# FFN phase: the b2 add and the final residual sum move from the Pool engine to the Vector engine

A Trainium2 kernel in raw Bass, reviewed for correctness before it was run.

## The reference

~~~python
import numpy as np
import jax
import jax.numpy as jnp
def _softmax(x, axis=-1):
    return jax.nn.softmax(x, axis=axis)
def _gelu(x):
    return jax.nn.gelu(x, approximate=True)
def _silu(x):
    return jax.nn.silu(x)
def _sigmoid(x):
    return jax.nn.sigmoid(x)
def _layernorm(x, axis=-1, eps=1e-05):
    m = jnp.mean(x, axis=axis, keepdims=True)
    v = jnp.var(x, axis=axis, keepdims=True)
    return (x - m) / jnp.sqrt(v + eps)
def _scatter_add(tgt, idx, src, axis=0):
    return tgt.at[idx].add(src)
def _segment_sum(src, seg, n):
    return jax.ops.segment_sum(src, seg, n)
kernel_name = 'mk_metaformer_d1_conv_nhwc768_r4_41262d'
def setup_inputs(seed: int=0):
    np.random.seed(seed)
    _w = jnp.asarray
    def _rec_inputs():
        import jax
        import jax.numpy as jnp
        _gk = jax.random.key(seed)
        x = -0.0005963 + 1.001 * jax.random.normal(jax.random.fold_in(_gk, 1), (4, 32, 32, 192), jnp.float32)
        return x
    x = _rec_inputs()
    def _L0_conv_setup():
        import jax, jax.numpy as jnp
        import numpy as np
        B, H, W, C = (4, 32, 32, 192)
        NH = 12
        HD = C // NH
        def _get_rel_pos(q_size, k_size, rel_pos):
            q_coords = jnp.arange(q_size)[:, None] * max(k_size / q_size, 1.0)
            k_coords = jnp.arange(k_size)[None, :] * max(q_size / k_size, 1.0)
            rel = (q_coords - k_coords + (k_size - 1) * max(q_size / k_size, 1.0)).astype(jnp.int32)
            return rel_pos[rel]
        key = jax.random.key(seed)
        ks = jax.random.split(key, 12)
        s = 1.0 / np.sqrt(C)
        return {'hidden_states': jax.random.normal(ks[0], (B, H, W, C), jnp.float32), 'Wq': jax.random.normal(ks[1], (C, C), jnp.float32) * s, 'bq': jax.random.normal(ks[2], (C,), jnp.float32) * 0.02, 'Wk': jax.random.normal(ks[3], (C, C), jnp.float32) * s, 'bk': jax.random.normal(ks[4], (C,), jnp.float32) * 0.02, 'Wv': jax.random.normal(ks[5], (C, C), jnp.float32) * s, 'bv': jax.random.normal(ks[6], (C,), jnp.float32) * 0.02, 'Wp': jax.random.normal(ks[7], (C, C), jnp.float32) * s, 'bp': jax.random.normal(ks[8], (C,), jnp.float32) * 0.02, 'rel_h': jax.random.normal(ks[9], (2 * H - 1, HD), jnp.float32) * 0.02, 'rel_w': jax.random.normal(ks[10], (2 * W - 1, HD), jnp.float32) * 0.02}
    _L0_conv_all = _L0_conv_setup()
    _L0_conv_in = {k: v for k, v in _L0_conv_all.items() if k in ('Wq', 'bq', 'Wk', 'bk', 'Wv', 'bv', 'Wp', 'bp', 'rel_h', 'rel_w')}
    del _L0_conv_all
    def _L0_ffn_setup():
        import jax, jax.numpy as jnp
        import numpy as np
        QN, QP = (-8, 7)
        def round_pass(x):
            return x + jax.lax.stop_gradient(jnp.round(x) - x)
        def _quant_act(x, alpha_a):
            a = alpha_a.mean()
            return round_pass(jnp.clip(x / a, QN, QP))
        def _quant_w(w, alpha_w):
            return round_pass(jnp.clip(w / alpha_w[:, None], QN, QP))
        key = jax.random.key(seed)
        ks = jax.random.split(key, 9)
        B, S, D, H = (16, 256, 192, 768)
        def unif(k, shape):
            return jax.random.uniform(k, shape, jnp.float32, 0.02, 0.1)
        return {'x0': jax.random.normal(ks[0], (B, S, D), jnp.float32), 'w1': jax.random.normal(ks[1], (H, D), jnp.float32) * 0.02, 'b1': jax.random.normal(ks[2], (H,), jnp.float32) * 0.02, 'alpha_w1': unif(ks[3], (H,)), 'alpha_a1': unif(ks[4], (D,)), 'w2': jax.random.normal(ks[5], (D, H), jnp.float32) * 0.02, 'b2': jax.random.normal(ks[6], (D,), jnp.float32) * 0.02, 'alpha_w2': unif(ks[7], (D,)), 'alpha_a2': unif(ks[8], (H,))}
    _L0_ffn_all = _L0_ffn_setup()
    _L0_ffn_in = {k: v for k, v in _L0_ffn_all.items() if k in ('w1', 'b1', 'alpha_w1', 'alpha_a1', 'w2', 'b2', 'alpha_w2', 'alpha_a2')}
    del _L0_ffn_all
    return {'x': x, 'L0_conv_Wq': _L0_conv_in['Wq'], 'L0_conv_bq': _L0_conv_in['bq'], 'L0_conv_Wk': _L0_conv_in['Wk'], 'L0_conv_bk': _L0_conv_in['bk'], 'L0_conv_Wv': _L0_conv_in['Wv'], 'L0_conv_bv': _L0_conv_in['bv'], 'L0_conv_Wp': _L0_conv_in['Wp'], 'L0_conv_bp': _L0_conv_in['bp'], 'L0_conv_rel_h': _L0_conv_in['rel_h'], 'L0_conv_rel_w': _L0_conv_in['rel_w'], 'L0_ffn_w1': _L0_ffn_in['w1'], 'L0_ffn_b1': _L0_ffn_in['b1'], 'L0_ffn_alpha_w1': _L0_ffn_in['alpha_w1'], 'L0_ffn_alpha_a1': _L0_ffn_in['alpha_a1'], 'L0_ffn_w2': _L0_ffn_in['w2'], 'L0_ffn_b2': _L0_ffn_in['b2'], 'L0_ffn_alpha_w2': _L0_ffn_in['alpha_w2'], 'L0_ffn_alpha_a2': _L0_ffn_in['alpha_a2']}
def reference(x, L0_conv_Wq, L0_conv_bq, L0_conv_Wk, L0_conv_bk, L0_conv_Wv, L0_conv_bv, L0_conv_Wp, L0_conv_bp, L0_conv_rel_h, L0_conv_rel_w, L0_ffn_w1, L0_ffn_b1, L0_ffn_alpha_w1, L0_ffn_alpha_a1, L0_ffn_w2, L0_ffn_b2, L0_ffn_alpha_w2, L0_ffn_alpha_a2):
    import jax
    import jax.numpy as jnp
    def _L0_conv_ref(hidden_states, Wq, bq, Wk, bk, Wv, bv, Wp, bp, rel_h, rel_w):
        import jax, jax.numpy as jnp
        import numpy as np
        B, H, W, C = (4, 32, 32, 192)
        NH = 12
        HD = C // NH
        def _get_rel_pos(q_size, k_size, rel_pos):
            q_coords = jnp.arange(q_size)[:, None] * max(k_size / q_size, 1.0)
            k_coords = jnp.arange(k_size)[None, :] * max(q_size / k_size, 1.0)
            rel = (q_coords - k_coords + (k_size - 1) * max(q_size / k_size, 1.0)).astype(jnp.int32)
            return rel_pos[rel]
        b, h, w, c = hidden_states.shape
        hw = h * w
        x = hidden_states.reshape(b, hw, c)
        def heads(t):
            return t.reshape(b, hw, NH, HD).transpose(0, 2, 1, 3).reshape(b * NH, hw, HD)
        q = heads(x @ Wq + bq)
        k = heads(x @ Wk + bk)
        v = heads(x @ Wv + bv)
        attn = jnp.einsum('bqd,bkd->bqk', q, k) / np.sqrt(HD)
        Rh = _get_rel_pos(h, h, rel_h)
        Rw = _get_rel_pos(w, w, rel_w)
        rq = q.reshape(b * NH, h, w, HD)
        rel_bias_h = jnp.einsum('bhwc,hkc->bhwk', rq, Rh)
        rel_bias_w = jnp.einsum('bhwc,wkc->bhwk', rq, Rw)
        attn = (attn.reshape(b * NH, h, w, h, w) + rel_bias_h[:, :, :, :, None] + rel_bias_w[:, :, :, None, :]).reshape(b * NH, hw, hw)
        attn = jax.nn.softmax(attn, axis=-1)
        out = jnp.einsum('bqk,bkd->bqd', attn, v)
        out = out.reshape(b, NH, h, w, HD).transpose(0, 2, 3, 1, 4).reshape(b, h, w, c)
        return out @ Wp + bp
    def _L0_ffn_ref(x0, w1, b1, alpha_w1, alpha_a1, w2, b2, alpha_w2, alpha_a2):
        import jax, jax.numpy as jnp
        import numpy as np
        QN, QP = (-8, 7)
        def round_pass(x):
            return x + jax.lax.stop_gradient(jnp.round(x) - x)
        def _quant_act(x, alpha_a):
            a = alpha_a.mean()
            return round_pass(jnp.clip(x / a, QN, QP))
        def _quant_w(w, alpha_w):
            return round_pass(jnp.clip(w / alpha_w[:, None], QN, QP))
        xq = _quant_act(x0, alpha_a1)
        wq1 = _quant_w(w1, alpha_w1)
        x1 = jnp.einsum('bsd,hd->bsh', xq, wq1)
        x1 = x1 * alpha_w1 * alpha_a1.mean() + b1
        x1 = jax.nn.gelu(x1, approximate=False)
        x1 = jnp.clip(x1, -10.0, 10.0)
        hq = _quant_act(x1, alpha_a2)
        wq2 = _quant_w(w2, alpha_w2)
        x2 = jnp.einsum('bsh,dh->bsd', hq, wq2)
        x2 = x2 * alpha_w2 * alpha_a2.mean() + b2
        return x2
    def _gn(v, G=32, eps=1e-05):
        B_, H_, W_, C_ = v.shape
        g = v.reshape(B_, H_, W_, G, C_ // G)
        m = jnp.mean(g, axis=(1, 2, 4), keepdims=True)
        s = jnp.var(g, axis=(1, 2, 4), keepdims=True)
        return ((g - m) / jnp.sqrt(s + eps)).reshape(v.shape)
    def _ln_c(v, eps=1e-06):
        m = jnp.mean(v, axis=-1, keepdims=True)
        s = jnp.var(v, axis=-1, keepdims=True)
        return (v - m) / jnp.sqrt(s + eps)
    def _ln_t(v, eps=1e-05):
        m = jnp.mean(v, axis=-1, keepdims=True)
        s = jnp.var(v, axis=-1, keepdims=True)
        return (v - m) / jnp.sqrt(s + eps)
    def _to_tokens(v):
        B_, H_, W_, C_ = v.shape
        return v.reshape(B_, H_ * W_, C_)
    def _from_tokens(t, like):
        return t.reshape(like.shape)
    x = x + _L0_conv_ref(_ln_c(x), L0_conv_Wq, L0_conv_bq, L0_conv_Wk, L0_conv_bk, L0_conv_Wv, L0_conv_bv, L0_conv_Wp, L0_conv_bp, L0_conv_rel_h, L0_conv_rel_w)
    t = _to_tokens(x)
    t = t + _L0_ffn_ref(_ln_t(t), L0_ffn_w1, L0_ffn_b1, L0_ffn_alpha_w1, L0_ffn_alpha_a1, L0_ffn_w2, L0_ffn_b2, L0_ffn_alpha_w2, L0_ffn_alpha_a2)
    x = _from_tokens(t, x)
    return x
_drawn_inputs = setup_inputs
def setup_inputs(seed=0):
    import zlib
    import numpy as np
    out = dict(_drawn_inputs(seed))
    spreads = {}
    factors = {'L0_conv_bq': 23.13,
     'L0_conv_bk': 200.0,
     'L0_conv_rel_h': 8.0,
     'L0_conv_rel_w': 8.0,
     'L0_ffn_b1': 44.136,
     'L0_ffn_alpha_w1': 21.672,
     'L0_ffn_b2': 2.737,
     'L0_ffn_alpha_w2': 22.84,
     'L0_ffn_alpha_a2': 200.0,
     'L0_conv_bp': 2.695,
     'L0_ffn_w1': 8.0,
     'L0_ffn_w2': 8.0}
    for name, (base, spread) in spreads.items():
        noise = np.random.default_rng([zlib.crc32(name.encode()), seed]).standard_normal(out[name].shape)
        drawn = base * np.exp(spread * noise) if base else spread * noise
        out[name] = jnp.asarray(drawn.astype(out[name].dtype))
    for name, factor in factors.items():
        out[name] = (out[name] * factor).astype(out[name].dtype)
    return out
~~~

## The kernel before

This version passed the check below.

Parts that the change does not touch are left out, as marked.

~~~python
from contextlib import ExitStack
import concourse.bass as bass
from concourse import mybir
F32 = mybir.dt.float32
F16 = mybir.dt.float16
BF16 = mybir.dt.bfloat16
ALU = mybir.AluOpType
ACT = mybir.ActivationFunctionType
AX_X = mybir.AxisListType.X
P = 128
BATCH, GRID, C = 4, 32, 192
SEQ = GRID * GRID
TOKENS = BATCH * SEQ
NH = 12
HD = C // NH
QUAD = 4
NQUAD = NH // QUAD
QC = QUAD * HD
UNITS = BATCH * NQUAD
REL = 2 * GRID - 1
HALF = C // 2
GROUP = 512
TILES = GROUP // P
GROUPS = TOKENS // GROUP
HID = 768
HT = HID // P
KT = SEQ // P
SLOT = 32
PER = 8
CHUNKS = GRID // PER
BLK = GRID // 2
MAGIC = 1.5 * 2.0 ** 23
QN, QP = -8.0, 7.0
# ... lines 34 to 36 left out
class Group:
    def __init__(self, it, s):
        self.it, self.s, self.n = it, s, it * 2 + s
        self.first = isinstance(it, int) and self.n == 0
# ... lines 41 to 43 left out
FIRST, LAST = Group(0, 0), Group(GROUPS // 2 - 1, 1)
# ... lines 45 to 47 left out
class Phase:
# ... lines 49 to 55 left out
    def sb(self, name, shape, dt):
        return self.stack.enter_context(self.nc.sbuf_tensor(f"{self.name}_{name}", shape, dt))
    def ps(self, name, shape, dt):
        return self.stack.enter_context(self.nc.psum_tensor(f"{self.name}_{name}", shape, dt))
    def sem(self, name):
        return self.stack.enter_context(self.nc.semaphore(f"{self.name}_{name}"))
# ... lines 62 to 73 left out
class Operands(Keep):
    VARIANTS = 5
    TILE_ORDER = (2, 3, 4, 5, 6, 7, 0, 1)
    VARIANT_OF = (3, 4, 0, 0, 1, 1, 2, 2)
    SEGMENTS = ((3, 0, P), (4, P, P), (0, 2 * P, 2 * P), (1, 4 * P, 2 * P), (2, 6 * P, 2 * P))
    A_AT, MAX_ROW, B_AT = 4 * HD, 4 * HD + 2 * BLK, 4 * HD + 2 * BLK + 2
    N_LOADS = 4 + 4 + 1 + 2 * (4 + 5)
    N_HOT = 5
# ... lines 82 to 133 left out
    def load_hot(self, sp, hot_a, hot_b, ones):
# ... lines 135 to 138 left out
        for at, hot, n in rows:
            sp.dma_start(self.mix_k[0][at:at + n, :, :], hot[0:n, :].unsqueeze(1).to_broadcast([n, QUAD, SEQ])).then_inc(self.hot_out, 16)
    def copy_hot(self, sp):
        sp.wait_ge(self.hot_out, 16 * self.N_HOT)
# ... lines 143 to 159 left out
    def load_bias(self, sp, u, i):
        ROW, COL = 0, 1
        a_parts = ((3, COL, 0), (0, ROW, 0), (1, COL, 0), (2, ROW, BLK))
        b_parts = ((3, ROW, 0), (4, ROW, BLK // 2), (0, COL, BLK), (1, ROW, BLK), (2, COL, BLK))
        for part in range(2):
            for at, n, fill in ((self.A_AT + part * BLK, BLK, a_parts), (self.B_AT + part * (BLK - 1), BLK - 1, b_parts)):
                for variant, t, first in fill:
                    src = self.bias_dram[bass.ds(u, 1), part, t, first * QUAD:(first + n) * QUAD, :]
                    src = src.rearrange("u (r j) q -> (u r) (j q)", j=QUAD)
                    if fill is a_parts and variant == 3:
                        sp.dma_start(self.mix_q[i][at:at + n, 3:5, :, :].rearrange("p v j t -> p v (j t)"),
                                     src.unsqueeze(1).to_broadcast([n, 2, QUAD * SEQ])).then_inc(self.loaded[i], 16)
                        continue
                    sp.dma_start(self.mix_q[i][at:at + n, variant, :, :].rearrange("p j t -> p (j t)"), src).then_inc(self.loaded[i], 16)
class FfnInputs(Keep):
    N_PARAMS = 3 + NH
# ... lines 176 to 205 left out
class RelTables(Keep):
# ... lines 207 to 224 left out
    def load(self, sp):
        for t, src in enumerate((self.rel_h, self.rel_w)):
            for part in range(2):
                sp.dma_start(self.rel_rows[t][part * QC:(part + 1) * QC, :], src.unsqueeze(1).to_broadcast([HD, QUAD, REL])).then_inc(self.rel_in, 16)
    def make(self, dve):
        own, own2 = self.own, self.own2
        dve.wait_ge(self.mask_step, 2)
        dve.tensor_reduce(own[:, :], own2[:, :, :].rearrange("p a j -> p j a"), AX_X, ALU.add).then_inc(self.own_made, 1)
        dve.wait_ge(self.rel_in, 16 * 4)
        dve.wait_ge(self.own_made, 1)
# ... lines 235 to 256 left out
def phase_project(nc, x, wq, bq, wk, bk, wv, bv, tables, ops, prepare, qk_dram, v_dram):
    with Phase(nc, "pr") as ph:
# ... lines 259 to 287 left out
        COL_TABLE_AT = ((1, 2), (GROUPS - 2, 1), (GROUPS - 1, 1), (GROUPS - 1, 2))
# ... lines 289 to 292 left out
        def _(sp):
# ... lines 294 to 308 left out
            def emit(g):
                if not (g.last or g.after(1).last):
                    sp.wait_ge(xn_done, g.n + 1)
                    load(g.after(2))
                image = g.it
                for c in range(3):
                    sp.wait_ge(hi_done, g.n * 3 + c + 1)
                    sp.wait_ge(lo_done, g.n * 3 + c + 1)
                    dst = qk_dram[bass.ds(image, 1), c, :, :, g.s * GROUP:(g.s + 1) * GROUP]
                    sp.dma_start(dst.rearrange("b h r t -> (b r) h t"), parts[g.s][:, c, :, :]).then_inc(stored[g.s], 16)
                    for half, quad in (((0, 0), (1, 1)), (), ((0, 2),))[c]:
                        for part in range(2):
                            sp.dma_start(ops.q_parts[quad][part * QC:(part + 1) * QC, bass.ds(image, 1), g.s * GROUP:(g.s + 1) * GROUP],
                                         parts[g.s][half * QC:(half + 1) * QC, c, part:part + 1, :]).then_inc(stored[g.s], 16)
                sp.wait_ge(v_out, g.n + 1)
                sp.dma_start(v_dram[bass.ds(image, 1), :, g.s * TILES:(g.s + 1) * TILES, :].rearrange("b p t e -> (b p) t e"),
                             v_st[g.s][:, :, :, :].rearrange("p t h e -> p t (h e)")).then_inc(stored[g.s], 16)
            each_group(sp, emit)
            for s in range(2):
                sp.wait_ge(stored[s], 16 * per_group * (GROUPS // 2))
        @block.gpsimd
        def _(pool):
# ... lines 331 to 334 left out
            def inverse_std(g):
                pool.wait_ge(aggr_done, g.n + 1)
                pool.tensor_tensor(out=var_eps[g.s][:, :], in0=meanvar[g.s][:, :, 1], in1=eps[:, :], op=ALU.add).then_inc(eps_done, 1)
                pool.wait_ge(eps_done, g.n + 1)
                pool.tensor_tensor(out=rstd[g.s][:, 0, :], in0=var_eps[g.s][:, :], in1=half_neg[:, :], op=ALU.pow).then_inc(pow_done, 1)
            inverse_std(FIRST)
            tables.make_mask(pool)
            def emit(g):
                if not g.last:
                    inverse_std(g.after(1))
                for c in range(3):
# ... lines 346 to 352 left out
        def _(dve):
            def normalise(g):
                x_g, st, mv, rs = x_in[g.s], stats[g.s], meanvar[g.s], rstd[g.s]
                dve.wait_ge(x_loaded[g.s], (g.it + 1) * 16)
                for t in range(TILES):
                    last = dve.bn_stats(st[:, t, :], x_g[:, t, :])
# ... lines 359 to 369 left out
                dve.wait_ge(newton, g.n * 3 + 2)
                dve.scalar_tensor_tensor(out=r1, in0=r2, scalar=1.5, in1=r0, op0=ALU.add, op1=ALU.mult).then_inc(newton, 1)
                dve.wait_ge(newton, g.n * 3 + 3)
                need(dve, t_done, g.n - 1)
# ... lines 374 to 380 left out
            for s in range(2):
                dve.memset(v_st[s][:, :, :, :], 1.0).then_inc(consts_made, 1)
            normalise(FIRST)
            tables.make(dve)
            for c in range(CHUNKS):
# ... lines 386 to 388 left out
            def emit(g):
                if not g.last:
                    normalise(g.after(1))
                need(dve, lo_done, (g.n - 1) * 3)
                for c in range(3):
                    dve.wait_ge(qk_done, g.n * 3 + c + 1)
                    dve.tensor_scalar(full[g.s][:, c, :], qk_ps[c][:, :], b_qk[:, c:c + 1], s_qk[:, c:c + 1], ALU.add, ALU.mult).then_inc(f32_done, 1)
                dve.wait_ge(v_done, g.n + 1)
                need(dve, stored[g.s], g.it * (16 * per_group))
                for t in range(TILES):
                    last = dve.tensor_tensor(v_st[g.s][:, t, :, 0:HD], v_ps[:, t, 0:C].rearrange("p (h d) -> p h d", d=HD),
                                             b_v[:, :].rearrange("p (h d) -> p h d", d=HD), ALU.add)
                last.then_inc(v_out, 1)
                if g.first:
                    for c in range(CHUNKS):
                        tables.make_low(dve, c)
            each_group(dve, emit)
        @block.scalar
        def _(act):
            def take_turned(g):
                act.wait_ge(t_done, g.n + 1)
                need(act, v_done, g.n - 1)
                act.activation(x_t[g.s][:, :, :], t_ps[0:HALF, :, :], ACT.Copy).then_inc(xt_ready, 1)
            take_turned(FIRST)
            def emit(g):
                need(act, stored[g.s], g.it * (16 * per_group))
                for c in range(3):
                    act.wait_ge(f32_done, g.n * 3 + c + 1)
                    act.activation(parts[g.s][:, c, 0, :], full[g.s][:, c, :], ACT.Copy).then_inc(hi_done, 1)
                    if c == 0 and not g.last:
                        take_turned(g.after(1))
                if g.first:
                    for c in range(CHUNKS):
                        tables.make_high(act, c)
            each_group(act, emit)
        @block.tensor
        def _(pe):
# ... lines 426 to 432 left out
            pe.wait_ge(ident_made, 1)
            turn(FIRST)
            pe.wait_ge(weights_in, 16 * n_weights)
            def emit(g):
                pe.wait_ge(xt_ready, g.n + 1)
                for c in range(3):
# ... lines 439 to 441 left out
                    last.then_inc(qk_done, 1)
                if not g.last:
                    turn(g.after(1))
                need(pe, v_out, g.n)
# ... lines 446 to 450 left out
def phase_rel_bias(nc, tables, bias_dram, ops, prepare):
    RING = 3
    TURN_AFTER = 4
    with Phase(nc, "rb") as ph:
# ... lines 455 to 458 left out
        mm_done, hi_done, lo_done = (ph.sem(n) for n in ("mm_done", "hi_done", "lo_done"))
        stored = [ph.sem("stored0"), ops.last_stored]
        prep = prepare(ph)
        block = ph.block()
# ... lines 463 to 472 left out
        def _(sp):
            for i, (quad, t) in enumerate(work):
                if i == 3:
                    sp.wait_ge(stored[0], 64)
                    sp.wait_ge(stored[1], 32)
                    ops.load_bias(sp, 0, 0)
                sp.wait_ge(hi_done, (i + 1) * chunks)
                sp.wait_ge(lo_done, (i + 1) * chunks)
                for part in range(2):
                    dst = bias_dram.rearrange("(b g) h t r q -> g h t r b q", g=NQUAD)[quad, part, t]
                    sp.dma_start(dst, stage[i % 2][:, part, :, :]).then_inc(stored[i % 2], 16)
                if i == 1:
                    ops.load_hot(sp, hot_a, hot_b, ones)
# ... lines 486 to 488 left out
            sp.wait_ge(ops.hot_out, 16 * ops.N_HOT)
            sp.wait_ge(stored[0], 32 * NQUAD)
        @block.tensor
        def _(pe):
# ... lines 493 to 508 left out
        def spots(i, t, ch):
            half, first = divmod(ch * PER, BLK)
            sums = b_ps[(i * chunks + ch) % RING]
            if t == 1:
                places = []
                for part in range(2):
                    st = stage[i % 2][:, part, :, :].rearrange("p b (R C r c) -> p (b R) C r c", R=2, C=2, r=BLK)
                    places.append(st[:, :, half, :, first:first + PER])
                yield sums[:, :, :, :].rearrange("p j b (R r) -> p (b R) r j", R=2), places[0], places[1]
                return
            for other in range(2):
                places = []
                for part in range(2):
                    st = stage[i % 2][:, part, :, :].rearrange("p b (R C r c) -> p b R C r c", R=2, C=2, r=BLK)
                    places.append(st[:, :, half, other, first:first + PER, :].rearrange("p b r c -> p r b c"))
                yield sums[:, :, :, other * BLK:(other + 1) * BLK], places[0], places[1]
        @block.scalar
        def _(act):
            for i, (quad, t) in enumerate(work):
                if i == 1:
                    for c in range(CHUNKS, 2 * CHUNKS):
                        tables.make_high(act, c)
                need(act, stored[i % 2], 32 * (i // 2))
                for ch in range(chunks):
                    k = i * chunks + ch
# ... lines 534 to 557 left out
def phase_attention(nc, ops, ffn_in, out_dram):
    STEPS = 2 * KT
    LAG = 2
    PRING = 4
    PIECES = QUAD * KT * 2
    PER_STEP = PIECES // STEPS
    LEAD = 3
    RING = 3
    with Phase(nc, "at") as ph:
        mix_q, mix_k, v_u, ident, ident16, sum_pick = ops.mix_q, ops.mix_k, ops.v_u, ops.ident, ops.ident16, ops.sum_pick
        MAX_ROW, TILE_ORDER = ops.MAX_ROW, ops.TILE_ORDER
# ... lines 569 to 587 left out
        class Unit:
            def __init__(self, u, image, static):
                self.u, self.image, self.buf = u, image, static % 3
                self.quad = static % NQUAD
                self.turn = image
                self.first, self.last = isinstance(u, int) and u == 0, isinstance(u, int) and u == UNITS - 1
            def after(self, k):
                static = self.buf + k
                return Unit(self.u + k, self.image + static // 3, static)
        BEFORE_FIRST = Unit(-1, -1, -1)
# ... lines 598 to 603 left out
        JOIN_AT, TURN_AT = {}, {}
# ... lines 605 to 608 left out
        O_AT = (LAG - 1, KT + LAG - 1)
        SUMS_AT = (O_AT[0] + 1, O_AT[1] + 1)
        SPREAD_AT = (SUMS_AT[0] + 1, SUMS_AT[1] + 1)
        BEFORE, AFTER = (0, 1, 1, 2, 2), 3
# ... lines 613 to 640 left out
        def wait_bank(pe, unit, *use):
            (kind, i), lag = before_of[use]
            if kind == "piece" and not (unit.last and lag == 0 and i >= PIECES):
                need(pe, reduced, (unit.u - lag) * PIECES + i + 1)
            if kind == "half":
                need(pe, norm_done, (unit.u - lag) * 2 + 1 - i)
            if kind == "maxima" and not (unit.last and lag == 0 and i < QUAD):
                need(pe, max_in, rows_in(unit.u - lag if i >= QUAD else unit.u - lag + 1, i))
            if unit.last and lag == 0 and (kind == "piece" and i >= PIECES or kind == "maxima" and i < QUAD):
# ... lines 650 to 654 left out
        def _(pool):
            def spread_max(unit, half, pair):
                heads, cols = slice(2 * pair, 2 * pair + 2), slice(half * GROUP, (half + 1) * GROUP)
                rows = mix_q[unit.buf][MAX_ROW:MAX_ROW + 2, :, heads, cols]
                pool.wait_ge(max_in, rows_in(unit.u, half * QUAD + 2 * pair + 1))
                pool.tensor_copy(rows[:, 1:, :, :], rows[:, 0:1, :, :].to_broadcast([2, ops.VARIANTS - 1, 2, GROUP])).then_inc(max_spread, 1)
            ffn_in.clear(pool)
            pool.wait_ge(ffn_in.wp_zeroed, 1)
# ... lines 663 to 665 left out
            def emit(unit):
                spread_max(unit, 1, 0)
                if unit.first:
                    pool.wait_ge(ops.last_stored, 32 * NQUAD)
                if unit.u + 2 < UNITS:
                    need(pool, pv_done, unit.u * STEPS)
                    ops.zero_max(pool, unit.after(2).buf)
                spread_max(unit, 1, 1)
                if not unit.last:
                    for pair in range(2):
                        spread_max(unit.after(1), 0, pair)
            each_unit(pool, emit)
        @block.sync
        def _(sp):
# ... lines 680 to 691 left out
            def emit(unit):
                if not unit.first:
                    store(unit.after(-1), 1)
                if not (isinstance(unit.u, int) and unit.u + 2 >= UNITS):
                    need(sp, pv_done, unit.u * STEPS)
                    load(unit.after(2))
# ... lines 698 to 701 left out
            ffn_in.load_biases(sp)
            ffn_in.load(sp, FIRST)
            ffn_in.load(sp, FIRST.after(1))
            store(Unit(UNITS - 1, BATCH - 1, UNITS - 1), 1)
            for half in range(2):
                sp.wait_ge(o_stored[half], 16 * UNITS)
        @block.tensor
        def _(pe):
            def piece(unit, at):
# ... lines 711 to 713 left out
                wait_bank(pe, unit, "piece", at)
                for variant, first, n in ops.SEGMENTS:
                    if first // GROUP == kh:
                        last = pe.matmul(r_bank("piece", at)[:, first % GROUP:first % GROUP + n],
                                         mix_q[owner.buf][:, variant, j, qt * P:(qt + 1) * P],
                                         mix_k[owner.buf][:, j, first:first + n], start=True, stop=True)
                last.then_inc(piece_done, 1)
            def turn(unit, half, pair):
# ... lines 722 to 752 left out
            def sums(unit, half):
                pe.wait_ge(o_out, unit.u * 2 + half + 1)
                need(pe, norm_done, unit.u * 2 + half)
                if not (unit.last and half == 1):
                    wait_bank(pe, unit.after(half), "half", half)
                for t in range(TILES):
                    last = pe.matmul(r_bank("half", half)[:, t * QUAD:(t + 1) * QUAD], o_sb[half][:, t * P:(t + 1) * P], sum_pick[:, :], start=True, stop=True)
                last.then_inc(sums_done, 1)
            def spread(unit, half):
                pe.wait_ge(inv_done, unit.u * 2 + half + 1)
                for t in range(TILES):
                    for j in range(QUAD):
                        at = t * QUAD + j
                        last = pe.matmul(r_bank("half", half)[j * SLOT:(j + 1) * SLOT, t * P:(t + 1) * P],
                                         inv[:, at:at + 1].to_broadcast([P, SLOT]), ident[:, :], start=True, stop=True, tile_position=(0, j * SLOT))
                last.then_inc(spread_done, 1)
            pe.wait_ge(consts, 4)
# ... lines 770 to 779 left out
            def emit(unit):
                nxt = unit.after(1)
                for n in range(STEPS):
                    if n % KT == 2:
                        pe.wait_ge(max_spread, unit.u * 4 + (n // KT + 1) * 2)
                    todo = [at for at in pieces(n) if at < PIECES or not unit.last]
                    if PIECES in todo and unit.first:
                        pe.wait_ge(ops.hot_copied, 32)
                    if PIECES in todo:
                        pe.wait_ge(loaded[nxt.buf], (nxt.turn + 1) * (16 * N_LOADS))
                        pe.wait_ge(ops.max_zeroed, nxt.u + 1)
                    for half, pair in turned_at(n):
                        if half == 1 or not unit.last:
                            turn(unit, half, pair)
                    for j in range(QUAD):
# ... lines 795 to 801 left out
                    if n >= LAG:
                        weigh(unit, n - LAG)
                    elif not unit.first:
                        weigh(unit.after(-1), STEPS + n - LAG)
                    for at in todo[AFTER:]:
                        piece(unit, at)
                    for half, owner in ((1, None if unit.first else unit.after(-1)), (0, unit)):
                        if owner and n == SUMS_AT[1 - half]:
                            sums(owner, half)
# ... lines 811 to 819 left out
        def _(act):
# ... lines 821 to 836 left out
            def emit(unit):
                for n in range(STEPS):
                    for half, pair in turned_at(n):
                        if half == 1 or not unit.last:
                            row_max_in(unit, half, pair)
                    exps(unit, n)
                    if n == O_AT[0] and not unit.first:
                        take_out(unit.after(-1), 1)
                    if n == O_AT[1]:
# ... lines 846 to 851 left out
        def _(dve):
# ... lines 853 to 873 left out
            def step_pieces(unit, n):
                for half, pair in joined_at(n):
                    if half == 1 or not unit.last:
                        join_max(unit, half, pair)
                for at in pieces(n):
                    if at < PIECES or not unit.last:
                        reduce_piece(unit, at)
            for n in range(STEPS):
# ... lines 882 to 887 left out
            def emit(unit):
                for n in range(STEPS):
                    step_pieces(unit, n)
                    for half, owner in ((1, None if unit.first else unit.after(-1)), (0, unit)):
                        if owner and n == SUMS_AT[1 - half]:
                            invert(owner, half)
# ... lines 894 to 899 left out
class Weights(Keep):
# ... lines 901 to 943 left out
    def scales(self, dve):
# ... lines 945 to 947 left out
        link(dve.reciprocal(self.inv_w2[:, :], self.aw2_sb[:, :]))
        link(dve.tensor_reduce(step[:, 0:1], self.aa1_row[:, :], AX_X, ALU.add))
        link(dve.tensor_reduce(step[:, 1:2], self.aa2_row[:, :], AX_X, ALU.add))
        link(dve.tensor_scalar(step[:, 2:3], step[:, 0:1], 1.0 / C, None, ALU.mult))
        link(dve.tensor_scalar(step[:, 3:4], step[:, 1:2], 1.0 / HID, None, ALU.mult))
# ... lines 953 to 955 left out
        for at, edge, limit, op in ((0, 10.0, QP, ALU.min), (1, -10.0, QN, ALU.max)):
            link(dve.tensor_scalar(self.bound[:, at:at + 1], self.inv_a2, edge, MAGIC, ALU.mult, ALU.add))
            link(dve.tensor_scalar(self.bound[:, 2 + at:3 + at], self.bound[:, at:at + 1], MAGIC + limit, None, op))
    def quantise(self, dve, which):
        raw, out, inv = ((self.w1_f, self.w1_q, self.inv_w1), (self.w2_f, self.w2_q, self.inv_w2))[which]
        for i in range(raw.shape[1]):
            last = dve.tensor_scalar(raw[:, i, :], raw[:, i, :], inv[:, i:i + 1], MAGIC, ALU.mult, ALU.add)
        self.chain(dve, last)
        self.chain(dve, dve.tensor_scalar(raw, raw, MAGIC + QP, MAGIC + QN, ALU.min, ALU.max))
        dve.tensor_scalar(out, raw, -MAGIC, None, ALU.add).then_inc(self.quantised, 1)
    def turn(self, pe, which):
        pe.wait_ge(self.quantised, which + 1)
# ... lines 968 to 987 left out
def phase_ffn(nc, ffn_in, wt, out):
    with Phase(nc, "ff") as ph:
        wp_sb, b2_row, b1_sb, x_in, att = ffn_in.wp_sb, ffn_in.b2_row, ffn_in.b1_sb, ffn_in.x_in, ffn_in.att
        params_in, x_loaded, att_loaded, N_PARAMS = ffn_in.params_in, ffn_in.x_loaded, ffn_in.att_loaded, ffn_in.N_PARAMS
        ident = ph.sb("ident", [P, P], BF16)
# ... lines 993 to 995 left out
        y = [ph.sb(f"y{s}", [P, TILES, C], F32) for s in range(2)]
        y_b = [ph.sb(f"y_b{s}", [P, TILES, C], F32) for s in range(2)]
        stats = [ph.sb(f"stats{s}", [P, TILES, 6], F32) for s in range(2)]
        meanvar = [ph.sb(f"meanvar{s}", [P, TILES, 2], F32) for s in range(2)]
# ... lines 1000 to 1010 left out
        hid_q = [ph.sb(f"hid_q{s}", [P, HT, GROUP], BF16) for s in range(2)]
        ffn = [ph.sb(f"ffn{s}", [P, TILES, C], F32) for s in range(2)]
        res = [ph.sb(f"res{s}", [P, TILES, C], F32) for s in range(2)]
        p_ps = ph.ps("p_ps", [P, TILES, 256], F32)
        t_ps = ph.ps("t_ps", [P, 2, GROUP], BF16)
        h_ps = [ph.ps(f"h_ps{i}", [P, GROUP], F32) for i in range(3)]
        f_ps = ph.ps("f_ps", [P, TILES, 256], F32)
        zeroed, ident_made, pool_consts, magic_made = (ph.sem(n) for n in ("zeroed", "ident_made", "pool_consts", "magic_made"))
        lowest_made = ph.sem("lowest_made")
        stored = [ph.sem(f"stored{s}") for s in range(2)]
        proj_done, y_done, yb_done, stats_done, aggr_done, eps_done, pow_done, newton = (
            ph.sem(n) for n in ("proj_done", "y_done", "yb_done", "stats_done", "aggr_done", "eps_done", "pow_done", "newton"))
        yn_done, yr_done, yi_done, yq_done, t_done, yt_ready = (
            ph.sem(n) for n in ("yn_done", "yr_done", "yi_done", "yq_done", "t_done", "yt_ready"))
        h_done, gelu_done, round_done, bound_done, hq_done = (
            ph.sem(n) for n in ("h_done", "gelu_done", "round_done", "bound_done", "hq_done"))
        f_done, scaled, res_done = (ph.sem(n) for n in ("f_done", "scaled", "res_done"))
        block = ph.block()
        out_v = out.rearrange("(n t p) c -> n p t c", t=TILES, p=P)
        half_h = HT // 2
        @block.sync
        def _(sp):
            def store(g):
                sp.wait_ge(res_done, g.n + 1)
                sp.dma_start(out_v[bass.ds(g.n, 1), :, :, :].rearrange("n p t c -> (n p) t c"), res[g.s][:, :, :]).then_inc(stored[g.s], 16)
            def emit(g):
                if not (g.last or g.after(1).last):
                    sp.wait_ge(y_done, g.n + 1)
                    ffn_in.load(sp, g.after(2))
                if not (g.first or g.after(-1).first):
                    store(g.after(-2))
            each_group(sp, emit)
            store(LAST.after(-1))
            store(LAST)
            for s in range(2):
                sp.wait_ge(stored[s], 16 * (GROUPS // 2))
        @block.gpsimd
        def _(pool):
            make_identity(pool, ident, zeroed, ident_made)
            pool.memset(eps[:, :], 1e-5).then_inc(pool_consts, 1)
            pool.memset(half_neg[:, :], -0.5).then_inc(pool_consts, 1)
            pool.wait_ge(pool_consts, 2)
            pool.wait_ge(params_in, 16 * N_PARAMS)
            def inverse_std(g):
                pool.wait_ge(aggr_done, g.n + 1)
                pool.tensor_tensor(out=var_eps[g.s][:, :], in0=meanvar[g.s][:, :, 1], in1=eps[:, :], op=ALU.add).then_inc(eps_done, 1)
                pool.wait_ge(eps_done, g.n + 1)
                pool.tensor_tensor(out=rstd[g.s][:, 0, :], in0=var_eps[g.s][:, :], in1=half_neg[:, :], op=ALU.pow).then_inc(pow_done, 1)
            def add_b2(g):
                pool.wait_ge(y_done, g.n + 1)
                need(pool, res_done, g.n - 1)
                pool.tensor_tensor(out=y_b[g.s][:, :, :], in0=y[g.s][:, :, :], in1=b2_row[:, :].unsqueeze(1).to_broadcast([P, TILES, C]),
                                   op=ALU.add).then_inc(yb_done, 1)
            def stage_c(g):
                pool.wait_ge(scaled, g.n + 1)
                pool.wait_ge(yb_done, g.n + 1)
                need(pool, stored[g.s], g.it * 16)
                pool.tensor_tensor(out=res[g.s][:, :, :], in0=ffn[g.s][:, :, :], in1=y_b[g.s][:, :, :], op=ALU.add).then_inc(res_done, 1)
            inverse_std(FIRST)
            inverse_std(FIRST.after(1))
            add_b2(FIRST)
            def emit(g):
                if not (g.last or g.after(1).last):
                    inverse_std(g.after(2))
                if not g.first:
                    stage_c(g.after(-1))
                if not g.last:
                    add_b2(g.after(1))
            each_group(pool, emit)
            stage_c(LAST)
        @block.vector
        def _(dve):
            def residual(g):
                st, mv, rs = stats[g.s], meanvar[g.s], rstd[g.s]
                dve.wait_ge(x_loaded[g.s], (g.it + 1) * 16)
                dve.wait_ge(proj_done, g.n + 1)
                need(dve, yb_done, g.n - 1)
                dve.tensor_tensor(y[g.s][:, :, :], p_ps[:, :, 0:C], x_in[g.s][:, :, :], ALU.add).then_inc(y_done, 1)
                dve.wait_ge(y_done, g.n + 1)
                for t in range(TILES):
                    last = dve.bn_stats(st[:, t, :], y[g.s][:, t, :])
                last.then_inc(stats_done, 1)
                dve.wait_ge(stats_done, g.n + 1)
                dve.memset(rs[:, 1, :], 0.0)
                for t in range(TILES):
                    last = dve.bn_aggr(mv[:, t, :], st[:, t, :])
                last.then_inc(aggr_done, 1)
            def normalise(g):
                mv, rs = meanvar[g.s], rstd[g.s]
                dve.wait_ge(pow_done, g.n + 1)
                r0, r1, r2 = (rs[:, i, :] for i in range(3))
                dve.tensor_tensor(r1, r0, r0, ALU.mult).then_inc(newton, 1)
                dve.wait_ge(newton, g.n * 3 + 1)
                dve.scalar_tensor_tensor(out=r2, in0=r1, scalar=-0.5, in1=var_eps[g.s][:, :], op0=ALU.mult, op1=ALU.mult).then_inc(newton, 1)
                dve.wait_ge(newton, g.n * 3 + 2)
                dve.scalar_tensor_tensor(out=r1, in0=r2, scalar=1.5, in1=r0, op0=ALU.add, op1=ALU.mult).then_inc(newton, 1)
                dve.wait_ge(newton, g.n * 3 + 3)
                for t in range(TILES):
                    last = dve.tensor_scalar(y_n[:, t, :], y[g.s][:, t, :], mv[:, t, 0:1], rs[:, 1, t:t + 1], ALU.subtract, ALU.mult)
                last.then_inc(yn_done, 1)
                dve.wait_ge(yn_done, g.n + 1)
                dve.tensor_scalar(y_r[:, :, :], y_n[:, :, :], wt.inv_a1, MAGIC, ALU.mult, ALU.add).then_inc(yr_done, 1)
                dve.wait_ge(yr_done, g.n + 1)
                dve.tensor_scalar(y_i[:, :, :], y_r[:, :, :], MAGIC + QP, -MAGIC, ALU.min, ALU.add).then_inc(yi_done, 1)
                dve.wait_ge(yi_done, g.n + 1)
                need(dve, t_done, g.n - 1)
                dve.tensor_scalar(y_q[g.s][:, :, :], y_i[:, :, :], QN, None, ALU.max).then_inc(yq_done, 1)
            def stage_b(g, hf):
                part = slice(hf * half_h, (hf + 1) * half_h)
                dve.wait_ge(round_done, g.n * 2 + hf + 1)
                dve.tensor_scalar(hid_i[:, part, :], hid_r[:, part, :], wt.bound[:, 2:3], -MAGIC, ALU.min, ALU.add).then_inc(bound_done, 1)
                dve.wait_ge(bound_done, g.n * 2 + hf + 1)
                if hf == 0:
                    need(dve, f_done, g.n - 1)
                dve.tensor_scalar(hid_q[g.s][:, part, :], hid_i[:, part, :], lowest[:, 0:1], None, ALU.max).then_inc(hq_done, 1)
            def stage_c(g):
                dve.wait_ge(f_done, g.n + 1)
                need(dve, res_done, g.n - 1)
                for t in range(TILES):
                    last = dve.tensor_tensor(ffn[g.s][:, t, :], f_ps[:, t, 0:C], wt.s2_row[:, :], ALU.mult)
                last.then_inc(scaled, 1)
            dve.memset(magic[:, :], MAGIC).then_inc(magic_made, 1)
            dve.tensor_scalar(lowest[:, :], wt.bound[:, 3:4], -MAGIC, None, ALU.add).then_inc(lowest_made, 1)
            dve.wait_ge(lowest_made, 1)
            residual(FIRST)
            normalise(FIRST)
            residual(FIRST.after(1))
            def emit(g):
                if not g.last:
                    normalise(g.after(1))
                stage_b(g, 0)
                if not (g.last or g.after(1).last):
                    residual(g.after(2))
                stage_b(g, 1)
                if not g.first:
                    stage_c(g.after(-1))
            each_group(dve, emit)
            stage_c(LAST)
        @block.scalar
        def _(act):
            act.wait_ge(magic_made, 1)
            act.wait_ge(params_in, 16 * N_PARAMS)
            def emit(g):
                act.wait_ge(t_done, g.n + 1)
                need(act, h_done, (g.n - 1) * HT)
                act.activation(y_t[g.s][:, :, :], t_ps[0:HALF, :, :], ACT.Copy).then_inc(yt_ready, 1)
                need(act, round_done, g.n * 2)
                for t in range(HT):
                    act.wait_ge(h_done, g.n * HT + t + 1)
                    act.activation(hid[:, t, :], h_ps[t % 3][:, :], ACT.Gelu, bias=b1_sb[:, t:t + 1], scale=wt.s1[:, t:t + 1]).then_inc(gelu_done, 1)
                need(act, bound_done, g.n * 2)
                for hf in range(2):
                    part = slice(hf * half_h, (hf + 1) * half_h)
                    act.wait_ge(gelu_done, g.n * HT + (hf + 1) * half_h)
                    act.activation(hid_r[:, part, :], hid[:, part, :], ACT.Identity, bias=magic[:, 0:1], scale=wt.inv_a2).then_inc(round_done, 1)
            each_group(act, emit)
        @block.tensor
        def _(pe):
            def project(g):
                pe.wait_ge(att_loaded[g.s], (g.it + 1) * 16)
                need(pe, y_done, g.n)
                for t in range(TILES):
                    for quad in range(NQUAD):
                        last = pe.matmul(p_ps[:, t, 0:C], att[g.s][:, quad, t * P:(t + 1) * P], wp_sb[:, quad, :],
                                         start=(quad == 0), stop=(quad == NQUAD - 1))
                last.then_inc(proj_done, 1)
            def hidden(g):
# ... lines 1178 to 1189 left out
            def second(g):
                need(pe, scaled, g.n)
                pe.wait_ge(hq_done, g.n * 2 + 2)
                for t in range(TILES):
# ... lines 1194 to 1197 left out
            pe.wait_ge(params_in, 16 * N_PARAMS)
            project(FIRST)
            project(FIRST.after(1))
            def emit(g):
                hidden(g)
                if not (g.last or g.after(1).last):
                    project(g.after(2))
                if not g.first:
                    second(g.after(-1))
            each_group(pe, emit)
            second(LAST)
def build(nc, a, out):
    qk_dram = nc.dram_tensor("qk_parts", (BATCH, 3, 2, P, SEQ), F16).ap()
    v_dram = nc.dram_tensor("v_rows", (BATCH, P, KT, NH * SLOT), F32).ap()
    bias_dram = nc.dram_tensor("bias_parts", (UNITS, 2, 2, P, SEQ), F16).ap()
    att_dram = nc.dram_tensor("att", (GROUPS, P, NQUAD, GROUP), F32).ap()
    with ExitStack() as kept:
        weights = Weights(nc, kept, a["w1"], a["alpha_w1"], a["alpha_a1"], a["w2"], a["alpha_w2"], a["alpha_w2_cols"], a["alpha_a2"])
        mix_q0 = kept.enter_context(nc.sbuf_tensor("op_mix_q0", [P, Operands.VARIANTS, QUAD, SEQ], F16))
# ... lines 1217 to 1226 left out
def kernel(**inputs):
# ... lines 1228 to 1233 left out
    for name, value in inputs.items():
# ... lines 1235 to 1247 left out
        for key, array in laid.items():
            array = _np.ascontiguousarray(array)
            arrays[f"in_{key}"] = array
            args[key] = nc.dram_tensor(f"in_{key}", array.shape, _mybir.dt.from_np(array.dtype), kind="ExternalInput").ap()
    out = nc.dram_tensor("out_0", (TOKENS, C), _mybir.dt.float32, kind="ExternalOutput").ap()
# ... lines 1253 to 1256 left out
~~~

## The change

The change takes the two full-width elementwise adds of the FFN phase off Pool and puts them on the Vector engine, where such adds run faster. `y_b = y + b2` is now formed in `residual`, right after `y`, and the output sum `res = ffn + y_b` closes `stage_c`. Producer and consumer then share one in-order engine, so the `yb_done` handshake and the `res_done` waits on the Vector engine are dropped. Per group, Pool keeps only the inverse standard deviation.

~~~diff
--- before.py
+++ after.py
@@ -1055,39 +1055,23 @@
                 pool.wait_ge(aggr_done, g.n + 1)
                 pool.tensor_tensor(out=var_eps[g.s][:, :], in0=meanvar[g.s][:, :, 1], in1=eps[:, :], op=ALU.add).then_inc(eps_done, 1)
                 pool.wait_ge(eps_done, g.n + 1)
                 pool.tensor_tensor(out=rstd[g.s][:, 0, :], in0=var_eps[g.s][:, :], in1=half_neg[:, :], op=ALU.pow).then_inc(pow_done, 1)
-            def add_b2(g):
-                pool.wait_ge(y_done, g.n + 1)
-                need(pool, res_done, g.n - 1)
-                pool.tensor_tensor(out=y_b[g.s][:, :, :], in0=y[g.s][:, :, :], in1=b2_row[:, :].unsqueeze(1).to_broadcast([P, TILES, C]),
-                                   op=ALU.add).then_inc(yb_done, 1)
-            def stage_c(g):
-                pool.wait_ge(scaled, g.n + 1)
-                pool.wait_ge(yb_done, g.n + 1)
-                need(pool, stored[g.s], g.it * 16)
-                pool.tensor_tensor(out=res[g.s][:, :, :], in0=ffn[g.s][:, :, :], in1=y_b[g.s][:, :, :], op=ALU.add).then_inc(res_done, 1)
             inverse_std(FIRST)
             inverse_std(FIRST.after(1))
-            add_b2(FIRST)
             def emit(g):
                 if not (g.last or g.after(1).last):
                     inverse_std(g.after(2))
-                if not g.first:
-                    stage_c(g.after(-1))
-                if not g.last:
-                    add_b2(g.after(1))
             each_group(pool, emit)
-            stage_c(LAST)
         @block.vector
         def _(dve):
             def residual(g):
                 st, mv, rs = stats[g.s], meanvar[g.s], rstd[g.s]
                 dve.wait_ge(x_loaded[g.s], (g.it + 1) * 16)
                 dve.wait_ge(proj_done, g.n + 1)
-                need(dve, yb_done, g.n - 1)
                 dve.tensor_tensor(y[g.s][:, :, :], p_ps[:, :, 0:C], x_in[g.s][:, :, :], ALU.add).then_inc(y_done, 1)
                 dve.wait_ge(y_done, g.n + 1)
+                dve.tensor_tensor(y_b[g.s][:, :, :], y[g.s][:, :, :], b2_row[:, :].unsqueeze(1).to_broadcast([P, TILES, C]), ALU.add)
                 for t in range(TILES):
                     last = dve.bn_stats(st[:, t, :], y[g.s][:, t, :])
                 last.then_inc(stats_done, 1)
                 dve.wait_ge(stats_done, g.n + 1)
@@ -1124,12 +1108,14 @@
                     need(dve, f_done, g.n - 1)
                 dve.tensor_scalar(hid_q[g.s][:, part, :], hid_i[:, part, :], lowest[:, 0:1], None, ALU.max).then_inc(hq_done, 1)
             def stage_c(g):
                 dve.wait_ge(f_done, g.n + 1)
-                need(dve, res_done, g.n - 1)
                 for t in range(TILES):
                     last = dve.tensor_tensor(ffn[g.s][:, t, :], f_ps[:, t, 0:C], wt.s2_row[:, :], ALU.mult)
                 last.then_inc(scaled, 1)
+                dve.wait_ge(scaled, g.n + 1)
+                need(dve, stored[g.s], g.it * 16)
+                dve.tensor_tensor(res[g.s][:, :, :], ffn[g.s][:, :, :], y_b[g.s][:, :, :], ALU.add).then_inc(res_done, 1)
             dve.memset(magic[:, :], MAGIC).then_inc(magic_made, 1)
             dve.tensor_scalar(lowest[:, :], wt.bound[:, 3:4], -MAGIC, None, ALU.add).then_inc(lowest_made, 1)
             dve.wait_ge(lowest_made, 1)
             residual(FIRST)
~~~

## The check

The check is the build for the chip, then a run in the instruction-level simulator with its race detector on. The run must end, and the outputs must be finite and agree with the reference within bounds. The ways it can end:

A. it passes
B. a data race: two accesses to the same memory (SBUF, PSUM or DRAM) that nothing orders, a PSUM bank conflict among them
C. a semaphore race: a wait that different increments can meet, or an increment or clear that is not ordered with a wait and can change what the wait sees
D. deadlock or hang: instructions wait on each other for ever, whether the build finds the cycle, the simulator stops, or the run times out
E. NaN or inf turns up in an output or on the way
F. wrong values: finite, but they differ from the reference by more than the check allows
G. a read of memory that was never written or still holds another tile's data, or an access out of bounds
H. the build refuses the kernel: no space, an operand or instruction that the hardware rules do not allow, or a check of the builder such as low-precision accumulation
I. the chip stops the program with an error

## The review, before the run

**y_b, least trusted.** The buffer is `y_b = [ph.sb(f"y_b{s}", ...) for s in range(2)]`, indexed by `g.s`, so groups g and g+2 share a slot. The new writer is `residual(g)` and the reader is the last line of `stage_c(g)`, both on DVE. Program order therefore decides what the reader sees.

`emit(g)` on DVE runs `normalise(g+1)`, `stage_b(g,0)`, `residual(g+2)`, `stage_b(g,1)`, `stage_c(g-1)`. With numbers:

- Before the loop: `residual(0)` writes slot 0 and `residual(1)` writes slot 1.
- `emit(0)`: `residual(2)` writes slot 0. There is no `stage_c`, because `if not g.first` skips it.
- `emit(1)`: `residual(3)` writes slot 1, then `stage_c(0)` reads slot 0, which holds group 2.
- `emit(2)`: `residual(4)` writes slot 0, then `stage_c(1)` reads slot 1, which holds group 3.

The write for g+2 happens in `emit(g)`, while the read for g happens in `emit(g+1)`. Three groups are live at once over two slots. GROUPS is 4096/512 = 8, so groups 0 to 5 add the residual of group g+2. Only groups 6 and 7 are right, since no later `residual` overwrites them.

The old Pool order was safe. `emit(g)` ran `stage_c(g-1)` and then `add_b2(g+1)`, so a slot was read before it was refilled. `y` itself was protected by `need(dve, yb_done, g.n - 1)`. `y` may still be refilled two groups ahead, but `y_b` has to live longer.

The error is a swap of residual rows between unrelated tokens, of order one per element. That is far beyond rounding, and every value stays finite.

**Would the race detector stop it first?** Both accesses are on DVE. The `y_b` write carries no increment, but the `bn_stats` after it increments `stats_done`, and DVE waits for that in the same `residual`. The kernel already relies on an increment on a later instruction to cover earlier ones on the same engine, as in the `last.then_inc` loops. Write-after-write and read-after-write on `y_b` are therefore ordered, only in the wrong sequence.

**b2_row.** DVE has no direct wait on `params_in`. PE waits for `16 * N_PARAMS` before `project(FIRST)`, and DVE waits for `proj_done`, so the load is ordered through PE.

**y.** The `y_b` add follows `dve.wait_ge(y_done, g.n + 1)`. The readers of `y` (`y_b`, `bn_stats`, `y_n`) are all on DVE ahead of the next write, and DVE waits on `stats_done` and `yn_done` after them and before that write, so dropping the `yb_done` wait is safe for `y`.

**ffn.** It is written in `stage_c` and read after `dve.wait_ge(scaled, g.n + 1)`. No other engine reads it now, and DVE waits on its own `bound_done` between that read and the next write of the slot, so dropping the `res_done` wait is safe. PE still uses `scaled` to protect `f_ps`, with the same counts.

**res.** `need(dve, stored[g.s], g.it * 16)` requires the store of g-2. SP waits for `res_done` at `g.n + 1`, with one increment per group and eight in all.

**Deadlock.** `stage_c(g-1)` in DVE `emit(g)` needs the store of g-3, issued in SP `emit(g-1)`. That store needs `stage_c(g-3)` from DVE `emit(g-2)`. `residual(g+2)` needs a load that SP issues before the store in the same trip. No cycle exists.

**Pool.** `inverse_std` keeps its order against `aggr_done`, and `normalise(g)` precedes `residual(g+2)`, so `var_eps` and `rstd` are safe. The unused `yb_done` is harmless.

**Shapes and build.** All operands are fp32 and start at partition 0. The broadcast of `b2_row` is unchanged, and the new operations read SBUF only.

Chances: A 3%, B 3%, C 1%, D 1%, E 0.5%, F 90%, G 0.5%, H 0.5%, I 0.5%.

Forecast: F

## The result

The version gave wrong values.

~~~text
output 0 (4, 32, 32, 192): relative error 1.218e+00 (under 2e-2 is asked for); farthest at (2, 0, 6, 170): -3.7197508811950684 for 2.722809314727783
~~~

## The repair

A later version passed the same check. Against the failing version:

~~~diff
--- before.py
+++ after.py
@@ -1064,19 +1064,18 @@
             each_group(pool, emit)
         @block.vector
         def _(dve):
             def residual(g):
                 st, mv, rs = stats[g.s], meanvar[g.s], rstd[g.s]
                 dve.wait_ge(x_loaded[g.s], (g.it + 1) * 16)
                 dve.wait_ge(proj_done, g.n + 1)
                 dve.tensor_tensor(y[g.s][:, :, :], p_ps[:, :, 0:C], x_in[g.s][:, :, :], ALU.add).then_inc(y_done, 1)
                 dve.wait_ge(y_done, g.n + 1)
-                dve.tensor_tensor(y_b[g.s][:, :, :], y[g.s][:, :, :], b2_row[:, :].unsqueeze(1).to_broadcast([P, TILES, C]), ALU.add)
                 for t in range(TILES):
                     last = dve.bn_stats(st[:, t, :], y[g.s][:, t, :])
                 last.then_inc(stats_done, 1)
                 dve.wait_ge(stats_done, g.n + 1)
                 dve.memset(rs[:, 1, :], 0.0)
                 for t in range(TILES):
                     last = dve.bn_aggr(mv[:, t, :], st[:, t, :])
                 last.then_inc(aggr_done, 1)
             def normalise(g):
@@ -1107,35 +1106,43 @@
                 if hf == 0:
                     need(dve, f_done, g.n - 1)
                 dve.tensor_scalar(hid_q[g.s][:, part, :], hid_i[:, part, :], lowest[:, 0:1], None, ALU.max).then_inc(hq_done, 1)
             def stage_c(g):
                 dve.wait_ge(f_done, g.n + 1)
                 for t in range(TILES):
                     last = dve.tensor_tensor(ffn[g.s][:, t, :], f_ps[:, t, 0:C], wt.s2_row[:, :], ALU.mult)
                 last.then_inc(scaled, 1)
                 dve.wait_ge(scaled, g.n + 1)
+                dve.wait_ge(yb_done, g.n + 1)
                 need(dve, stored[g.s], g.it * 16)
                 dve.tensor_tensor(res[g.s][:, :, :], ffn[g.s][:, :, :], y_b[g.s][:, :, :], ALU.add).then_inc(res_done, 1)
+            def add_b2(g):
+                dve.wait_ge(y_done, g.n + 1)
+                need(dve, res_done, g.n - 1)
+                dve.tensor_tensor(y_b[g.s][:, :, :], y[g.s][:, :, :], b2_row[:, :].unsqueeze(1).to_broadcast([P, TILES, C]), ALU.add).then_inc(yb_done, 1)
             dve.memset(magic[:, :], MAGIC).then_inc(magic_made, 1)
             dve.tensor_scalar(lowest[:, :], wt.bound[:, 3:4], -MAGIC, None, ALU.add).then_inc(lowest_made, 1)
             dve.wait_ge(lowest_made, 1)
             residual(FIRST)
             normalise(FIRST)
             residual(FIRST.after(1))
+            add_b2(FIRST)
             def emit(g):
                 if not g.last:
                     normalise(g.after(1))
                 stage_b(g, 0)
                 if not (g.last or g.after(1).last):
                     residual(g.after(2))
                 stage_b(g, 1)
                 if not g.first:
                     stage_c(g.after(-1))
+                if not g.last:
+                    add_b2(g.after(1))
             each_group(dve, emit)
             stage_c(LAST)
         @block.scalar
         def _(act):
             act.wait_ge(magic_made, 1)
             act.wait_ge(params_in, 16 * N_PARAMS)
             def emit(g):
                 act.wait_ge(t_done, g.n + 1)
                 need(act, h_done, (g.n - 1) * HT)
~~~

## Which parts matter

Each of these was run through the same check:

- only the part of the repair at lines 1073 to 1073 (from `dve.tensor_tensor(y_b[g.s][:, :, :], y[g.s][:, :, :], b2_row[:, :].uns`) of the failing version: read memory that it had not written, or went out of bounds ("RuntimeError: Attempt to read data for sbuf tensor ff_y_b0 (id: 77) accessed memory that's potentially conflicting with /   - op_mix_q1 (line 57, ")
- only the part of the repair at lines 1116 to 1118 (from `need(dve, stored[g.s], g.it * 16)`) of the failing version: deadlocked ("DeadlockException: Deadlock detected! / simulate(): machine quiescent with 23 timeline(s) still parked — deadlock: /   core 0 I-11566: parked on SemWait { wait: SyncWait { sync_type: semaphore, id: 201, ant_name: Some("ff_res_done"), wait_mode: sem_ge_imm, wait_value: Some(1), wait_reg: None }, receive_overhead_ns: 0 }")
- the repair without its part at lines 1073 to 1073 (from `dve.tensor_tensor(y_b[g.s][:, :, :], y[g.s][:, :, :], b2_row[:, :].uns`) of the failing version: gave wrong values, as before
- the repair without its part at lines 1124 to 1124 (from `def emit(g):`) of the failing version: read memory that it had not written, or went out of bounds ("RuntimeError: Attempt to read data for sbuf tensor ff_y_b0 (id: 77) accessed memory that's potentially conflicting with /   - op_mix_q1 (line 57, ")
- the repair without its part at lines 1133 to 1133 (from `each_group(dve, emit)`) of the failing version: deadlocked ("DeadlockException: Deadlock detected! / simulate(): machine quiescent with 21 timeline(s) still parked — deadlock: /   core 0 I-11571: parked on SemWait { wait: SyncWait { sync_type: semaphore, id: 201, ant_name: Some("ff_res_done"), wait_mode: sem_ge_imm, wait_value: Some(2), wait_reg: None }, receive_overhead_ns: 0 }")

## Why

The fault is the place of one line, `dve.tensor_tensor(y_b[g.s][:, :, :], y[g.s][:, :, :], b2_row...)` inside `residual`, while the reader stays in `stage_c`. `y_b` has two slots, chosen by `g.s`, so groups g and g+2 share one.

In `emit(g)` on the Vector engine the order is `normalise(g+1)`, `stage_b(g,0)`, `residual(g+2)`, `stage_b(g,1)`, `stage_c(g-1)`. The slot of group g is refilled for g+2 in `emit(g)`, but `stage_c(g)` reads it only in `emit(g+1)`.

Counted out: `residual(0)` fills slot 0 before the loop. `emit(0)` runs `residual(2)` into slot 0, and `emit(1)` ends with `stage_c(0)`, which reads group 2's rows.

GROUPS is 4096/512 = 8, and `residual` stops at group 7. So groups 0 to 5 get the residual of group g+2, while 6 and 7 are right.

The reported farthest point fits. (2, 0, 6) is token 2·1024 + 6 = 2054, which lies in group 4. `residual(6)` runs in `emit(4)` and `stage_c(4)` in `emit(5)`.

The size fits too, if the error is a norm ratio and uncorrelated residual rows dominate the output: √(2·6/8) is about 1.22, against 1.218. The definition of the measure is not shown.

No race is reported: writer and reader are on one engine, with waits between them, such as the one on `stats_done` that follows the write. The accesses are ordered, in the wrong sequence.

The repair takes the write out of `residual` and puts it in `add_b2`. That function is called once for FIRST before the loop, then as `add_b2(g.after(1))` after `stage_c(g.after(-1))`. Groups g-1 and g+1 share a slot, so it is now read before it is refilled. The source `y` is still intact, since `residual(g+3)` comes in the next trip. This is a cure: the right rows are read.

The runs of parts settle which lines count:

- The repair without the removal at 1073 still gave wrong values. With both writers present, `residual(g+2)` overwrites what `add_b2(g)` stored before `stage_c(g)` reads it. The new `yb_done` wait and `res_done` need do not protect the slot. Removing the early write is the decisive line.
- The removal alone leaves `y_b` with no writer, and the read of `ff_y_b0` is refused.
- The part at 1116 to 1118 alone adds the wait and defines `add_b2` without calling it. In Vector code order, `dve.wait_ge(yb_done, g.n + 1)` stands before the `res` add that increments `res_done`. Nothing increments `yb_done`, so the Vector engine stops there. Sync's `store` of group 0 waits for `res_done` to reach 1, the value printed.
- Without the call at 1124, `add_b2(1)` in `emit(0)` raises `yb_done` to 1. `stage_c(0)` passes its wait and reads slot 0, which was never written.
- Without the call at 1133, `yb_done` stays at 1. `stage_c(1)` waits for 2 before its `res` add, and Sync waits for `res_done` at 2, as printed.

The move to the Vector engine is not the fault. The repair keeps both adds there and does not restore the dropped `res_done` wait in `stage_c` or the `yb_done` need in `residual`.

The evidence does not settle whether the repair needs its `yb_done` wait and `res_done` need at all. No run drops only those. Program order places the accesses, but the Trainium skill's page "VectorE: DVE Perf Modes" reports stale reads between consecutive instructions of that engine with no semaphore between them, so order alone does not show that the waits are spare.

## On a chip

Yes: the chip would return the same kind of wrong rows with no error. By the code, the early overwrite and the late read are both on the Vector engine, and the Trainium skill's PSUM page describes that engine's queue as strict FIFO. The engine also waits on `stats_done` and later semaphores between the two accesses, so the wrong order would be kept every time.

## The review in hindsight

The review was right. The deciding step was to write out the trips: "`emit(1)`: `residual(3)` writes slot 1, then `stage_c(0)` reads slot 0, which holds group 2." It then asked whether the race detector would speak first, and closed that by noting that both accesses are on one engine, with waits in between. The farthest point, in group 4, lies among the groups 0 to 5 it named.

There is one real flaw. It says "Three groups are live at once over two slots." The count is four. After `residual(3)` in `emit(1)`, groups 0, 1, 2 and 3 are all written in sequence and none has been read by `stage_c`.

The forecast does not suffer, but a repair built on that number would. With three slots, `residual(3)` would refill slot 0 just before `stage_c(0)` reads it. With the write left in `residual`, four slots would be needed. Neither was run.

## What to carry to other kernels

When work moves to another engine and joins an existing function, it takes on that function's place in the pipeline. Count, trip by trip, how many groups are written and not yet read, and compare that with the number of slots. A handshake dropped because both ends are on one engine may have been holding back a refill. Program order there does not replace the waits between a write and its read, and even with those waits the order that is kept can be the wrong one. Here, adding the repair's waits and its `add_b2` calls while the early write remained still gave wrong values; in the version that passed, the write stands behind the read.
